# A change to a kernel

A Trainium2 kernel in Tile for eight cores. Each change is traced through the code before it is run; then its result is given, and at the end why.

## The inputs

The reference program's inputs, by name, type and shape, before any split over the cores:

~~~text
x: bfloat16 [2, 128, 64, 64]
L0_conv_gn_w: bfloat16 [128]
L0_conv_gn_b: bfloat16 [128]
L0_conv_w_qkv: bfloat16 [384, 128]
L0_conv_b_qkv: bfloat16 [384]
L0_conv_w_proj: bfloat16 [128, 128]
L0_conv_b_proj: bfloat16 [128]
L1_ffn_sigma: bfloat16 [16]
L1_ffn_phi: bfloat16 [4096, 16]
L1_ffn_M_u: bfloat16 [4, 3, 128, 128]
L1_ffn_M_phi_plus: bfloat16 [4, 16, 128, 128]
L1_ffn_M_phi_minus: bfloat16 [4, 16, 128, 128]
L1_ffn_log_weights: bfloat16 [4]
L1_ffn_gumbel: bfloat16 [4]
~~~

## The kernel

This version passes the check below.

~~~python
import numpy as np
import ml_dtypes
import concourse.bass as bass
from concourse import mybir
BF = mybir.dt.bfloat16
F32 = mybir.dt.float32
U32 = mybir.dt.uint32
AF = mybir.ActivationFunctionType
OP = mybir.AluOpType
GROUP = [list(range(8))]
def input_shard_spec():
    return {}
def _tables():
    bf = ml_dtypes.bfloat16
    tb = {}
    dh, h, w = 64, 64, 64
    inv = 1.0 / 10000.0 ** (np.arange(0, dh, 2, dtype=np.float32) / dh)
    fh = np.arange(h, dtype=np.float32)[:, None] * inv[None, :]
    fh_ = np.broadcast_to(fh[:, None, :], (h, w, 32))
    fw_ = np.broadcast_to(fh[None, :, :], (h, w, 32))
    fr = np.concatenate([fh_, fw_], axis=-1).reshape(h * w, dh)
    tb["cs"] = np.stack([np.repeat(t, 2, axis=1).T for t in (np.cos(fr), np.sin(fr))]).astype(bf)
    ident = np.eye(128)
    R = np.zeros((128, 128))
    for j in range(64):
        R[2 * j, 2 * j + 1] = -1
        R[2 * j + 1, 2 * j] = 1
    J = np.zeros((128, 128))
    for p in range(64):
        J[p, 64 + p] = -1
        J[64 + p, p] = 1
    E32 = np.zeros((128, 32))
    I64 = np.zeros((128, 64))
    for q in range(128):
        x = q % 32
        E32[q, 15 - x // 2 + 16 * (x % 2)] = 1
        I64[q, q % 64] = 1
    perm = np.arange(128).reshape(2, 4, 16).transpose(1, 0, 2).reshape(128)
    E16 = np.eye(16)[np.arange(128) % 16]
    tb["mats"] = np.concatenate([ident, R.T, J.T[:, perm], E32, I64, ident[:, perm], E16], axis=1).astype(bf)
    g = np.zeros((128, 128), np.float32)
    for c in range(128):
        g[c, (c // 4) * 4:(c // 4) * 4 + 4] = 0.25 / 8
    tb["gmat"] = g
    f = np.arange(32)
    th = 2 * np.pi * (f[:, None] + 0.5) * np.arange(33)[None, :] / 64
    dft = np.stack([np.cos(th), -np.sin(th)], -1)
    tb["dft"] = np.stack([dft[4 * r:4 * r + 4, :32].transpose(1, 0, 2).reshape(256) for r in range(8)]).astype(bf)
    idf = []
    for r in range(8):
        a = np.stack([np.cos(th), -np.sin(th)], 0)[:, :, 4 * r:4 * r + 4] / 32
        idf.append(np.broadcast_to(a.reshape(1, 2, 1, 128), (4, 2, 16, 128)).reshape(128, 128))
    tb["idft"] = np.stack(idf).astype(np.float32).astype(bf)
    cm = np.zeros((8, 32, 2, 4, 2))
    for r in range(8):
        for half in range(2):
            t = th[4 * r:4 * r + 4, 1:33] if half == 0 else th[4 * r:4 * r + 4, 0:32]
            cm[r, :, half, :, 0] = np.cos(t).T
            cm[r, :, half, :, 1] = -np.sin(t).T
        cm[r, 31, 0] = 0
    tb["cm"] = cm.reshape(8, 32, 16).astype(bf)
    sel = np.zeros((8, 32, 32, 2))
    for r in range(1, 8):
        sel[r, 30, 4 * r - 1, 0] = 1
        sel[r, 31, 4 * r - 1, 1] = 1
    tb["sel"] = sel.reshape(8, 32, 64).astype(bf)
    m = np.zeros((4, 4096))
    for i, fr_ in enumerate((1, 2, 4, 8)):
        m[i, :4096 // fr_] = 1
    tb["mask"] = m.astype(bf)
    return tb
def kernel(tc, ins, outs):
    nc = tc.nc
    out = outs[0]
    tb = {k: nc.inline_tensor(v, name="tb_" + k) for k, v in _tables().items()}
    xin = ins["x"]
    V, S, G, T_, Y = nc.vector, nc.scalar, nc.gpsimd, nc.tensor, nc.sync
    SC = float(1.0 / np.sqrt(32.0))
    pid = nc.sync.partition_id()
    PADF = 128
    DEN_LO, DEN_HI, VAR_LO = 2.0 ** -40, 2.0 ** 60, 1e-3
    dsk = nc.dram_tensor("dsk", [2, PADF + 128 * 128], BF)
    with tc.sbuf_pool(name="cst", bufs=1) as cst, \
         tc.sbuf_pool(name="big", bufs=4) as big, \
         tc.sbuf_pool(name="kvp", bufs=1) as kvp, \
         tc.sbuf_pool(name="wk", bufs=1) as wk, \
         tc.sbuf_pool(name="rot", bufs=2) as rot, \
         tc.sbuf_pool(name="pp", bufs=4) as pp, \
         tc.psum_pool(name="ps", bufs=2) as psS, \
         tc.psum_pool(name="pm", bufs=2) as psM, \
         tc.psum_pool(name="pa", bufs=1) as psA:
        def stile():
            return psS.tile([128, 1024], F32, name="S")
        def pm(shape=None, dt=F32):
            return psM.tile(shape or [128, 512], dt, name="pm")
        pcv = pm
        x_sb, xo_raw = [], []
        mats = cst.tile([128, 624], BF, name="mats")
        gmat = cst.tile([128, 128], F32, name="gmat")
        wq = cst.tile([128, 3, 128], BF, name="wq")
        wp = cst.tile([128, 128], BF, name="wp")
        vecs = cst.tile([128, 6], BF, name="vecs")
        xf = [xin[b].rearrange("c h w -> c (h w)") for b in range(2)]
        xo = [cst.tile([128, 512], BF, name=f"xo{b}") for b in range(2)]
        for b in range(2):
            Y.dma_start(out=xo[b][:], in_=xf[b][:, bass.ds(pid * 512, 512)])
        S.dma_start(out=mats[:], in_=tb["mats"][:, :])
        S.dma_start(out=wq[:], in_=ins["L0_conv_w_qkv"].rearrange("(t o) c -> o t c", o=128))
        S.dma_start(out=gmat[:], in_=tb["gmat"][:, :])
        S.dma_start(out=vecs[:, 0:1], in_=ins["L0_conv_gn_w"].rearrange("(c o) -> c o", o=1))
        S.dma_start(out=vecs[:, 1:2], in_=ins["L0_conv_gn_b"].rearrange("(c o) -> c o", o=1))
        S.dma_start(out=vecs[:, 2:5], in_=ins["L0_conv_b_qkv"].rearrange("(t c) -> c t", c=128))
        x0 = big.tile([128, 4096], BF, name="b8")
        rt = [big.tile([128, 4096], BF, name="b8") for _ in range(2)]
        cs_o = cst.tile([128, 2, 512], BF, name="cs_o")
        Y.dma_start(out=cs_o[:], in_=tb["cs"][:, :, bass.ds(pid * 512, 512)].rearrange("t c n -> c t n"))
        bp = cst.tile([1, 128], BF, name="bp")
        for lo, hi in ((0, 512), (512, 1536), (1536, 2560), (2560, 4096)):
            Y.dma_start(out=x0[:, lo:hi], in_=xf[0][:, lo:hi])
            for i in range(2):
                Y.dma_start(out=rt[i][:, lo:hi], in_=tb["cs"][i, :, lo:hi])
            if lo == 512:
                Y.dma_start(out=wp[:], in_=ins["L0_conv_w_proj"][:, :])
                Y.dma_start(out=bp[:], in_=ins["L0_conv_b_proj"].rearrange("(o c) -> o c", o=1))
        x1 = big.tile([128, 4096], BF, name="b8")
        Y.dma_start(out=x1[:], in_=xf[1])
        x_sb = [x0, x1]
        ident = mats[:, 0:128]
        rT = mats[:, 128:256]
        jT = mats[:, 256:384]
        e32 = mats[:, 384:416]
        i64 = mats[:, 416:480]
        identP = mats[:, 480:608]
        e16 = mats[:, 608:624]
        ones = cst.tile([128, 128], BF, name="ones")
        V.memset(ones[:], 1.0)
        zer = cst.tile([128, 128], BF, name="zer")
        V.memset(zer[:], 0.0)
        cb = cst.tile([128, 4], F32, name="cb")
        V.memset(cb[:, 0:1], 1e-6)
        V.memset(cb[:, 1:2], 1e-5)
        V.memset(cb[:, 2:3], -128.0)
        S.preload_act_table_set("natural_log_exp_and_others")
        wT = cst.tile([128, 6, 128], BF, name="wT")
        bias = cst.tile([128, 4], F32, name="bias")
        p = pm()
        T_.matmul(p[:, 0:256], lhsT=wq[:, 0, :], rhs=mats[:, 0:256], start=True, stop=True)
        T_.matmul(p[:, 256:512], lhsT=wq[:, 1, :], rhs=mats[:, 0:256], start=True, stop=True)
        V.tensor_copy(wT[:, 0:4, :], p[:].rearrange("p (a b) -> p a b", a=4))
        p = pcv()
        T_.matmul(p[:, 0:2], lhsT=rT, rhs=vecs[:, 2:4], start=True, stop=True)
        V.tensor_copy(bias[:, 0:4:2], vecs[:, 2:4])
        V.tensor_copy(bias[:, 1:4:2], p[:, 0:2])
        def late_weights():
            p = pcv()
            T_.matmul(p[:, 0:128], lhsT=wq[:, 2, :], rhs=ident, start=True, stop=True)
            V.tensor_copy(wT[:, 4, :], p[:, 0:128])
            yield
            p = pcv()
            T_.matmul(p[:, 0:128], lhsT=wp[:], rhs=ident, start=True, stop=True)
            V.tensor_copy(wT[:, 5, :], p[:, 0:128])
            yield
            yield
            p = pcv()
            T_.matmul(p[0:1, 0:128], lhsT=vecs[:, 4:5], rhs=wT[:, 5, :], start=True, stop=True)
            V.tensor_tensor(be[:], p[0:1, 0:128], bp[:], op=OP.add)
        be = cst.tile([1, 128], BF, name="be")
        def rsqrt_ln(dst, var, bias_ap, scale=1.0):
            S.activation(out=dst, in_=var, func=AF.Ln, bias=bias_ap, scale=scale)
            S.activation(out=dst, in_=dst, func=AF.Exp, scale=-0.5)
        def gather(dst, src):
            with tc.collective(replica_groups=GROUP, shared_outs=[dst], sems=1) as cc:
                (recv,) = cc.sems
                cc.remote_dma_broadcast_einops(dst, src, remote_sem=recv, repeat="R p f -> S p R f")
                cc.wait_inc(recv, 16, acquire=[dst])
        def gn_stats():
            bs = wk.tile([128, 2, 6], F32, name="bs")
            own = cst.tile([128, 2, 2], F32, name="own")
            every = cst.tile([128, 8, 4], F32, name="every")
            mv = cst.tile([128, 6, 2], F32, name="mv")
            for b in range(2):
                V.bn_stats(bs[:, b, :], xo[b][:])
                V.bn_aggr(own[:, b, :], bs[:, b, :])
                V.scalar_tensor_tensor(own[:, b, 1:2], own[:, b, 0:1], own[:, b, 0:1], own[:, b, 1:2], op0=OP.mult, op1=OP.add)
            gather(every[:], own[:].rearrange("p a b -> p (a b)"))
            V.tensor_reduce(mv[:, 0:2, :].rearrange("p k b -> p b k"), every[:].rearrange("p r (b k) -> p b k r", b=2), axis=mybir.AxisListType.X, op=OP.add)
            p = pm()
            T_.matmul(p[:, 0:4], lhsT=gmat[:], rhs=mv[:, 0:2, :].rearrange("p a b -> p (a b)"), start=True, stop=True)
            V.tensor_copy(mv[:, 0:2, :].rearrange("p a b -> p (a b)"), p[:, 0:4])
            mean, ex2 = mv[:, 0, :], mv[:, 1, :]
            V.tensor_tensor(mv[:, 2, :], mean, mean, op=OP.mult)
            V.tensor_tensor(mv[:, 2, :], mv[:, 2, :], ex2, op=OP.subtract)
            n = 4.0 * 4096.0
            rsqrt_ln(mv[:, 3, :], mv[:, 2, :], cb[:, 0:1], scale=-n / (n - 1.0))
            V.tensor_tensor(mv[:, 4, :], mv[:, 3, :], vecs[:, 0:1].to_broadcast([128, 2]), op=OP.mult)
            V.tensor_tensor(mv[:, 5, :], mean, mv[:, 4, :], op=OP.mult)
            V.tensor_tensor(mv[:, 5, :], mv[:, 5, :], vecs[:, 1:2].to_broadcast([128, 2]), op=OP.subtract)
            for b in range(2):
                stat[b] = (mv[:, 4, b:b + 1], mv[:, 5, b:b + 1])
        def norm_own(b):
            after(V.tensor_scalar(xo[b][:], xo[b][:], stat[b][0], stat[b][1], op0=OP.mult, op1=OP.subtract))
        stat, kvs, qs = {}, {}, {}
        last = [None]
        def after(inst):
            if last[0] is not None:
                tc.add_manual_dep(inst.ins, last[0].ins.name, mybir.DependencyInfo(mybir.DependencyClass.NoSync, mybir.DependencyReason.DATA), reason="order")
        def rope(dst, xsl, wi, bi, cs, sn):
            n = xsl.free_size()
            pk, pr = pm()[:, 0:n], pm()[:, 0:n]
            T_.matmul(pk, lhsT=wT[:, wi, :], rhs=xsl, start=True, stop=True)
            T_.matmul(pr, lhsT=wT[:, wi + 1, :], rhs=xsl, start=True, stop=True)
            t1 = rot.tile([128, 512], BF, name="t1")
            t2 = rot.tile([128, 512], BF, name="t2")
            V.scalar_tensor_tensor(t1[:, 0:n], pk, bias[:, bi:bi + 1], cs, op0=OP.add, op1=OP.mult)
            V.scalar_tensor_tensor(t2[:, 0:n], pr, bias[:, bi + 1:bi + 2], sn, op0=OP.add, op1=OP.mult)
            last[0] = V.tensor_tensor(dst, t1[:, 0:n], t2[:, 0:n], op=OP.add)
        def prep_q(b, lo=0, hi=512):
            if lo == 0:
                qs[b] = wk.tile([128, 512], BF, name=f"q{b}")
                kvs[b] = kvp.tile([128, 2, 4096], BF, name=f"kv{b}")
            rope(qs[b][:, lo:hi], xo[b][:, lo:hi], 0, 0, cs_o[:, 0, lo:hi], cs_o[:, 1, lo:hi])
        def prep_k(b, c, lo=0, hi=512):
            A, nB = stat[b]
            sl = slice(c * 512 + lo, c * 512 + hi)
            xs = x_sb[b][:, sl]
            after(V.tensor_scalar(xs, xs, A, nB, op0=OP.mult, op1=OP.subtract))
            rope(kvs[b][:, 0, sl], xs, 2, 2, rt[0][:, sl], rt[1][:, sl])
        def prep_v(b, c):
            sl = slice(c * 512, (c + 1) * 512)
            pv = pm()
            for i in range(4):
                T_.matmul(pv[:, i * 128:(i + 1) * 128], lhsT=x_sb[b][:, c * 512 + i * 128:c * 512 + (i + 1) * 128], rhs=wT[:, 4, :], start=True, stop=True)
            V.tensor_copy(kvs[b][:, 1, sl], pv[:])
        def ln_stats(src, mv, rs, i0, i1, tag):
            st = wk.tile([128, 4, 6], F32, name=f"ls{tag}")
            for i in range(i0, i1):
                V.bn_stats(st[:, i, :], src[:, i, :])
            for i in range(i0, i1):
                V.bn_aggr(mv[:, i, :], st[:, i, :])
        def ln_apply(src, dst, mv, rs, i0, i1):
            for i in range(i0, i1):
                V.tensor_scalar(dst[:, i, 0:128], src[:, i, :], mv[:, i, 0:1], rs[:, i:i + 1], op0=OP.subtract, op1=OP.mult)
        def transpose_to(dst, src, i0, i1):
            n = (i1 - i0) * 128
            pt = pm([128, n], BF)
            for i in range(i0, i1):
                T_.transpose(pt[:, (i - i0) * 128:(i - i0 + 1) * 128], src[:, i, 0:128], ident)
            V.tensor_copy(dst, pt[:])
        def burst(n):
            p = pm()
            for _ in range(n):
                T_.matmul(p[:, 0:480], lhsT=zer[:], rhs=mats[:, 0:480], start=True, stop=True)
        def warm(acc, n=1):
            for _ in range(n):
                for h in range(4):
                    T_.matmul(acc[32 * h:32 * h + 32, 0:256], lhsT=zer[:, 0:32], rhs=mats[:, 0:256], start=False, stop=False, skip_group_check=True, tile_position=(0, 32 * h))
        def job0(b, half, u, box, mrow=None):
            hp, s0 = u % 2, (u // 2) * 2
            def qk():
                sp = stile()
                for j in range(2):
                    for h2 in range(2):
                        h = 2 * hp + h2
                        T_.matmul(sp[:, h2 * 512 + j * 256:h2 * 512 + j * 256 + 256], lhsT=kvs[b][32 * h:32 * h + 32, 0, (s0 + j) * 128:(s0 + j + 1) * 128], rhs=qs[b][32 * h:32 * h + 32, half * 256:half * 256 + 256], start=True, stop=mrow is None)
                        if mrow is not None:
                            T_.matmul(sp[:, h2 * 512 + j * 256:h2 * 512 + j * 256 + 256], lhsT=ones[32 * h:32 * h + 1, :], rhs=mrow[32 * h:32 * h + 1, 0:256], start=False, stop=True, tile_position=(32 * h, 0))
                box[u] = sp
            def ex():
                P = pp.tile([128, 1024], BF, name="P")
                S.activation(out=P[:], in_=box[u][:], func=AF.Exp, scale=SC)
                box[u] = P
            def av():
                if u == 1:
                    cur[0] = box["acc"] = psA.tile([128, 512], F32, name="acc")
                    T_.matmul(box["acc"][:], lhsT=zer[:, 0:128], rhs=wT[:, 0:4, :].rearrange("p a b -> p (a b)"), start=True, stop=False, skip_group_check=True)
                if hp == 0:
                    return
                acc = box["acc"]
                if busy[0] == 0:
                    warm(acc, 1 if dense[0] else 2)
                for j in range(2):
                    s = s0 + j
                    for dn in range(2):
                        for h in range(4):
                            P = box[u - 1 + h // 2]
                            lh = ones[:, 0:32] if dn else kvs[b][:, 1, s * 128 + 32 * h:s * 128 + 32 * h + 32]
                            T_.matmul(acc[32 * h:32 * h + 32, dn * 256:dn * 256 + 256], lhsT=lh, rhs=P[:, (h % 2) * 512 + j * 256:(h % 2) * 512 + j * 256 + 256], start=False, stop=(s == 31 and dn == 1), skip_group_check=True, tile_position=(0, 32 * h))
                if u == 31:
                    box["o"] = wk.tile([128, 512], F32, name="o0")
                    V.tensor_copy(box["o"][:], acc[:])
            return qk, ex, av
        def post0(b, half, box, res):
            o = box["o"]
            if half == 0:
                res["ok"] = wk.tile([128, 4], F32, name=f"ok{b}")
            ok = res["ok"]
            ck = rot.tile([128, 256], F32, name="t1")
            V.tensor_scalar(ck[:], o[:, 256:512], DEN_LO, DEN_HI, op0=OP.max, op1=OP.min)
            V.tensor_tensor(ck[:], ck[:], o[:, 256:512], op=OP.is_equal)
            V.tensor_reduce(ok[:, half:half + 1], ck[:], axis=mybir.AxisListType.X, op=OP.min)
            yield
            yield
            yield
            S.activation(out=o[:, 256:512], in_=o[:, 256:512], func=AF.Ln)
            S.activation(out=o[:, 256:512], in_=o[:, 256:512], func=AF.Exp, scale=-1.0)
            if busy[0] == 0:
                warm(cur[0], 4)
            yield
            a = wk.tile([128, 256], BF, name="a0")
            V.tensor_tensor(a[:], o[:, 0:256], o[:, 256:512], op=OP.mult)
            yield
            yield
            if half == 0:
                res["t"] = wk.tile([128, 4, 128], F32, name="t")
                res["n1"] = wk.tile([128, 2, 516], BF, name="n1")
                res["mv"] = wk.tile([128, 4, 2], F32, name=f"lma{b}")
                res["rs"] = wk.tile([128, 4], F32, name=f"lra{b}")
                res["n1T"] = wk.tile([128, 512], BF, name="n1T")
                V.memset(res["n1"][:, :, 256:516], 1.0)
            t, mv, rs = res["t"], res["mv"], res["rs"]
            i0, i1 = 2 * half, 2 * half + 2
            pt = pm([128, 2, 128])
            for i in range(2):
                sl = slice(i * 128, (i + 1) * 128)
                xl = slice(half * 256 + i * 128, half * 256 + (i + 1) * 128)
                T_.matmul(pt[:, i, :], lhsT=a[:, sl], rhs=wT[:, 5, :], start=True, stop=False)
                T_.matmul(pt[:, i, :], lhsT=xo[b][:, xl], rhs=ident, start=False, stop=False)
                T_.matmul(pt[:, i, :], lhsT=ones[0:1, :], rhs=be[:], start=False, stop=True)
            V.tensor_copy(t[:, i0:i1, :], pt[:])
            ln_stats(t, mv, rs, i0, i1, f"a{b}")
            yield
            yield
            yield
            rsqrt_ln(rs[:, i0:i1], mv[:, i0:i1, 1], cb[:, 1:2])
            nn = res["n1"][:, half, 256:516].rearrange("p (a b) -> p a b", a=2)
            V.tensor_scalar(nn[:, :, 129], mv[:, i0:i1, 1], VAR_LO, ok[:, half:half + 1], op0=OP.is_ge, op1=OP.mult)
            for i in range(2):
                V.tensor_scalar(nn[:, i, 0:128], t[:, i0 + i, :], mv[:, i0 + i, 0:1], rs[:, i0 + i:i0 + i + 1], op0=OP.subtract, op1=OP.mult)
            yield
            yield
            transpose_to(res["n1"][:, half, 0:256], nn, 0, 2)
            G.tensor_copy(res["n1T"][:, half * 256:half * 256 + 256], res["n1"][:, half, 0:256])
            res[f"a{half}"] = wk.tile([128, 8, 516], BF, name=f"n1all{half}")
            gather(res[f"a{half}"][:], res["n1"][:, half, :])
        def job1(b, u, box, res, mrow=None):
            half, r = u // 8, u % 8
            def qk():
                ps = stile()
                al = res[f"a{half}"]
                for j in range(2):
                    T_.matmul(ps[:, j * 512:(j + 1) * 512], lhsT=al[:, r, j * 128:(j + 1) * 128], rhs=res["n1T"][:], start=True, stop=mrow is None)
                    if mrow is not None:
                        T_.matmul(ps[:, j * 512:(j + 1) * 512], lhsT=ones[0:1, :], rhs=mrow[0:1, :], start=False, stop=True)
                box[u] = ps
            def ex():
                P = pp.tile([128, 1024], BF, name="P")
                S.activation(out=P[:], in_=box[u][:], func=AF.Exp, bias=-128.0 if mrow is None else 0.0)
                box[u] = P
            def av():
                if u == 0:
                    box["acc"] = [psA.tile([128, 3, 129], F32, name="acc" if b else "cv"), pm([128, 129])]
                    T_.matmul(box["acc"][0][:].rearrange("p a b -> p (a b)"), lhsT=zer[:, 0:128], rhs=wT[:, 0:4, :].rearrange("p a b -> p (a b)")[:, 0:387], start=True, stop=False, skip_group_check=True)
                a3, a1 = box["acc"]
                al, P = res[f"a{half}"], box[u]
                for j in range(2):
                    for i in range(4):
                        last = u == 15 and j == 1
                        T_.matmul(a3[:, i, :] if i < 3 else a1[:], lhsT=P[:, j * 512 + i * 128:j * 512 + (i + 1) * 128], rhs=al[:, r, 256 + j * 130:256 + j * 130 + 129], start=(i == 3 and u == 0 and j == 0), stop=(last and i >= 2), skip_group_check=True)
                if u == 15:
                    t1 = wk.tile([128, 4, 128], F32, name="t1f")
                    rr = wk.tile([128, 4], F32, name="r1")
                    V.reciprocal(rr[:, 0:3], a3[:, :, 128])
                    V.reciprocal(rr[:, 3:4], a1[:, 128:129])
                    for i in range(4):
                        src = a3[:, i, 0:128] if i < 3 else a1[:, 0:128]
                        V.scalar_tensor_tensor(t1[:, i, :], src, rr[:, i:i + 1], res["t"][:, i, :], op0=OP.mult, op1=OP.add)
                    box["t1"] = t1
            return qk, ex, av
        okp = cst.tile([128, 4], F32, name="okp")
        okf = cst.tile([1, 1], U32, name="okf")
        def agree():
            okb = rot.tile([128, 1], BF, name="okb")
            V.tensor_reduce(okb[:], okp[:], axis=mybir.AxisListType.X, op=OP.min)
            p = pm()
            T_.matmul(p[0:1, 0:1], lhsT=okb[:], rhs=ones[:, 0:1], start=True, stop=True)
            V.tensor_scalar(okf[:], p[0:1, 0:1], 127.5, None, op0=OP.is_lt)
        def max0(b, half):
            mc = wk.tile([128, 2, 4, 8], F32, name="mO")
            mb = wk.tile([128, 2, 4], BF, name="U")
            for i in range(2):
                for h in range(4):
                    for c in range(8):
                        p = pm()
                        T_.matmul(p[:], lhsT=qs[b][32 * h:32 * h + 32, half * 256 + i * 128:half * 256 + i * 128 + 128], rhs=kvs[b][32 * h:32 * h + 32, 0, c * 512:(c + 1) * 512], start=True, stop=True)
                        V.tensor_reduce(mc[:, i, h, c:c + 1], p[:], axis=mybir.AxisListType.X, op=OP.max)
            V.tensor_reduce(mb[:], mc[:], axis=mybir.AxisListType.X, op=OP.max)
            row = rot.tile([128, 512], BF, name="t2")
            V.memset(row[:], 0.0)
            for h in range(4):
                p = pm()
                for i in range(2):
                    T_.matmul(p[32 * h:32 * h + 1, i * 128:(i + 1) * 128], lhsT=mb[:, i, h:h + 1], rhs=ident, start=True, stop=True, tile_position=(0, 32 * h))
                V.tensor_scalar(row[32 * h:32 * h + 1, 0:256], p[32 * h:32 * h + 1, 0:256], -1.0, None, op0=OP.mult)
            return row
        def max1(res):
            mc = wk.tile([128, 4, 8], F32, name="mO")
            mb = wk.tile([128, 4], BF, name="U")
            for i in range(4):
                for c in range(8):
                    p = pm()
                    for half in range(2):
                        T_.matmul(p[:, half * 256:half * 256 + 256], lhsT=res["n1T"][:, i * 128:(i + 1) * 128], rhs=res[f"a{half}"][:, c, 0:256], start=True, stop=True)
                    V.tensor_reduce(mc[:, i, c:c + 1], p[:], axis=mybir.AxisListType.X, op=OP.max)
            V.tensor_reduce(mb[:], mc[:], axis=mybir.AxisListType.X, op=OP.max)
            row = rot.tile([128, 512], BF, name="t2")
            p = pm()
            for i in range(4):
                T_.matmul(p[0:1, i * 128:(i + 1) * 128], lhsT=mb[:, i:i + 1], rhs=ident, start=True, stop=True)
            V.tensor_scalar(row[0:1, :], p[0:1, :], -1.0, None, op0=OP.mult)
            return row
        def guarded():
            def run(js):
                for j in js:
                    for part in j:
                        part()
            Y.dma_start(out=xo[0][:], in_=xf[0][:, bass.ds(pid * 512, 512)])
            Y.dma_start(out=xo[1][:], in_=xf[1][:, bass.ds(pid * 512, 512)])
            for b in range(2):
                x_sb[b] = big.tile([128, 4096], BF, name="b8")
                Y.dma_start(out=x_sb[b][:], in_=xf[b])
                for i in range(2):
                    rt[i] = big.tile([128, 4096], BF, name="b8")
                    Y.dma_start(out=rt[i][:], in_=tb["cs"][i])
                norm_own(b)
                prep_q(b)
                for c in range(8):
                    prep_k(b, c)
                    prep_v(b, c)
                res = {}
                for half in range(2):
                    row, box = max0(b, half), {}
                    run([job0(b, half, s, box, row) for s in range(32)])
                    drain(post0(b, half, box, res))
                row, box = max1(res), {}
                run([job1(b, u, box, res, row) for u in range(16)])
                drain(post1(b, box, res))
                drain(stu(b, res, True))
        def post1(b, box, res):
            t1 = box["t1"]
            mv = wk.tile([128, 4, 2], F32, name="lmb")
            rs = wk.tile([128, 4], F32, name="lrb")
            ln_stats(t1, mv, rs, 0, 4, "b")
            yield
            yield
            yield
            rsqrt_ln(rs[:], mv[:, :, 1], cb[:, 1:2])
            n2 = wk.tile([128, 4, 128], BF, name="n2")
            ln_apply(t1, n2, mv, rs, 0, 4)
            res["aN2"] = wk.tile([128, 8, 512], BF, name="aN2")
            gather(res["aN2"][:], n2[:].rearrange("p a b -> p (a b)"))
            for half in range(2):
                al = res[f"a{half}"][:, :, 256:516].rearrange("p r (a c) -> p r a c", a=2)[:, :, :, 129]
                V.tensor_reduce(okp[:, 2 * b + half:2 * b + half + 1], al, axis=mybir.AxisListType.XY, op=OP.min)
            t1b = wk.tile([128, 4, 128], BF, name="t1b")
            G.tensor_copy(t1b[:], t1[:])
            yield
            yield
            res["t1T"] = wk.tile([128, 512], BF, name="t1T")
            transpose_to(res["t1T"][:], t1b, 0, 4)
            res["n2T"] = wk.tile([128, 514], BF, name="n2T")
            transpose_to(res["n2T"][:, 2:514], n2, 0, 4)
        spc, tmat = [], []
        def stu_prep():
            lg = cst.tile([1, 8], F32, name="lg")
            lb = cst.tile([1, 8], BF, name="lb")
            mx = cst.tile([1, 8], F32, name="mx")
            mi = cst.tile([1, 8], U32, name="mi")
            Y.dma_start(out=lb[:, 0:4], in_=ins["L1_ffn_log_weights"].rearrange("(o c) -> o c", o=1))
            Y.dma_start(out=lb[:, 4:8], in_=ins["L1_ffn_gumbel"].rearrange("(o c) -> o c", o=1))
            ph = big.tile([32, 128, 16], BF, name="b8")
            Y.dma_start(out=ph[:], in_=ins["L1_ffn_phi"].rearrange("(m r) k -> m r k", m=32))
            sg = cst.tile([32, 16], BF, name="sg")
            sgf = cst.tile([32, 16], F32, name="sgf")
            Y.dma_start(out=sg[:], in_=ins["L1_ffn_sigma"].rearrange("(o k) -> o k", o=1).to_broadcast([32, 16]))
            V.memset(lg[:], -3.0e38)
            after(V.tensor_tensor(lg[:, 0:4], lb[:, 0:4], lb[:, 4:8], op=OP.add))
            V.max_with_indices(mx[:], mi[:], lg[:])
            idx = nc.sync.value_load(mi[0:1, 0:1], min_val=0, max_val=3)
            mp = big.tile([128, 16, 128], BF, name="b8")
            mm = big.tile([128, 16, 128], BF, name="b8")
            Y.dma_start(out=mp[:], in_=ins["L1_ffn_M_phi_plus"][bass.ds(idx, 1)].rearrange("a k d e -> d (a k) e"))
            Y.dma_start(out=mm[:], in_=ins["L1_ffn_M_phi_minus"][bass.ds(idx, 1)].rearrange("a k d e -> d (a k) e"))
            mu = cst.tile([128, 3, 128], BF, name="mu")
            Y.dma_start(out=mu[:], in_=ins["L1_ffn_M_u"][bass.ds(idx, 1)].rearrange("a k d e -> d (a k) e"))
            mk = cst.tile([128, 512], BF, name="mk")
            msrc = tb["mask"][bass.ds(idx, 1), bass.ds(pid * 512, 512)]
            Y.dma_start(out=mk[:], in_=msrc.to_broadcast([128, 512]))
            W = cst.tile([128, 16, 2, 128], BF, name="W")
            spc.extend([W, mu, mk])
            G.tensor_tensor(W[:, :, 0, :], mp[:], mm[:], op=OP.add)
            G.tensor_tensor(W[:, :, 1, :], mp[:], mm[:], op=OP.subtract)
            for _ in range(6):
                yield
            S.activation(out=sgf[:], in_=sg[:], func=AF.Ln)
            S.activation(out=sgf[:], in_=sgf[:], func=AF.Exp, scale=0.25)
            V.tensor_tensor(ph[:], ph[:], sgf[:].unsqueeze(1).to_broadcast([32, 128, 16]), op=OP.mult)
            cm = cst.tile([32, 16], BF, name="cm")
            Y.dma_start(out=cm[:], in_=tb["cm"][bass.ds(pid, 1)].rearrange("a m n -> (a m) n"))
            ext = big.tile([16, 2, 16, 64], BF, name="b8")
            for _ in range(10):
                yield
            for ch in range(4):
                yield
                p = pm()
                T_.matmul(p[0:16, :], lhsT=cm[:], rhs=ph[:, ch * 32:(ch + 1) * 32, :].rearrange("m r k -> m (r k)"), start=True, stop=True)
                for eo in range(2):
                    V.tensor_copy(ext[:, eo, :, ch * 16:(ch + 1) * 16], p[0:16, :].rearrange("p (i two k) -> p two k i", two=2, k=16)[:, eo])
            for eo in range(2):
                for half in range(2):
                    dst = bass.AP(dsk, eo * (PADF + 16384) + PADF + half * 64, [[2048, 8], [128, 16], [1, 64]])
                    Y.dma_start(out=dst, in_=ext[8 * half:8 * half + 8, eo, :, :])
            zpad = bass.AP(dsk, 0, [[PADF + 16384, 2], [1, PADF]])
            Y.dma_start(out=zpad, in_=zer[0:2, 0:PADF])
            Tt = cst.tile([128, 2, 4, 16, 2, 64], BF, name="Tt")
            for f in range(4):
                for slot in range(2):
                    tmp = big.tile([128, 2, 16, 128], BF, name="b8")
                    for par in range(2):
                        eo = slot if par == 0 else 1 - slot
                        sh = 1 if (par == 1 and slot == 0) else 0
                        src = bass.AP(dsk, eo * (PADF + 16384) + PADF + f * 4096 - sh - 63, [[1, 64], [1, 4096]])
                        Y.dma_start(out=tmp[64 * par:64 * par + 64].rearrange("p a b c -> p (a b c)"), in_=src)
                    V.tensor_copy(Tt[:, slot, f].rearrange("p k c x -> p c k x"), tmp[:, :, :, 64:128])
            spc.append(Tt)
        def tr_prep():
            dc = cst.tile([128, 256], BF, name="dc")
            Y.dma_start(out=dc[:], in_=tb["dft"][bass.ds(pid, 1), :].to_broadcast([128, 256]))
            D = cst.tile([128, 32, 258], BF, name="D")
            for j in range(32):
                G.tensor_tensor(D[:, j, 0:256].rearrange("p (f x) -> p f x", x=32), e32.unsqueeze(1).to_broadcast([128, 8, 32]), dc[:, 8 * j:8 * j + 8].unsqueeze(2).to_broadcast([128, 8, 32]), op=OP.mult)
            Y.dma_start(out=D[96:128, :, 256:258], in_=tb["sel"][bass.ds(pid, 1)].rearrange("a q (j x) -> (a q) j x", x=2))
            ic = cst.tile([128, 128], BF, name="ic")
            Y.dma_start(out=ic[:], in_=tb["idft"][bass.ds(pid, 1)].rearrange("a c n -> (a c) n"))
            I = cst.tile([128, 128, 16], BF, name="I")
            for j in range(4):
                G.tensor_tensor(I[:, 32 * j:32 * j + 32, :], e16.unsqueeze(1).to_broadcast([128, 32, 16]), ic[:, 32 * j:32 * j + 32].unsqueeze(2).to_broadcast([128, 32, 16]), op=OP.mult)
            tmat.extend([D, I])
        def stu(b, res, tail):
            (W, mu, mk, Tt), (D, I) = spc, tmat
            t1T, n2T, aN2 = res["t1T"], res["n2T"], res["aN2"]
            ev = [0]
            def evac(dst, src):
                ev[0] += 1
                if (tail or mode[0]) and ev[0] % 2 == 0:
                    S.activation(out=dst, in_=src, func=AF.Copy)
                else:
                    V.tensor_copy(dst, src)
            U = wk.tile([128, 8, 2, 4, 16], BF, name="U")
            def dft(groups, tiles):
                for j in range(32):
                    for g, pt in zip(groups, tiles):
                        n = 258 if g == 3 else 256
                        T_.matmul(pt[:, 0:n], lhsT=aN2[32 * g:32 * g + 32, j // 4, (j % 4) * 128:(j % 4 + 1) * 128], rhs=D[32 * g:32 * g + 32, j, 0:n], start=(j == 0), stop=(j == 31), tile_position=(32 * g, 0))
                    if j % 4 == 3 and j < 31:
                        yield "hold"
                for g, pt in zip(groups, tiles):
                    evac(U[:, :, :, 3 - g, :], pt[:, 0:256].rearrange("p (f e x) -> p f e x", f=8, e=2))
                    if g == 3:
                        V.tensor_copy(n2T[:, 0:2], pt[:, 256:258])
                yield
            if tail:
                sa, sb = stile(), stile()
                yield from dft((0, 1, 2, 3), (sa[:, 0:512], sa[:, 512:1024], sb[:, 0:512], sb[:, 512:1024]))
            else:
                yield from dft((0, 1), (pm(), pm()))
                yield from dft((2, 3), (pm(), pm()))
                yield
            mO = wk.tile([128, 4, 2, 128], BF, name="mO")
            aO = kvp.tile([128, 4, 8, 256], BF, name=f"kv{b}")
            zt = {}
            def proj2(f, st):
                c, kk = st // 4, (st % 4) * 2
                kh, k0 = kk // 4, (kk % 4) * 2
                if c == 0 and kk % 4 == 0:
                    zt[f, kh] = big.tile([128, 8, 2, 2, 128], BF, name="b8")
                z = zt[f, kh]
                wide = (tail and (f > 0 or st % 3 < 2)) or (not tail and mode[0])
                if wide:
                    sp = stile()
                    ps = [sp[:, 0:512], sp[:, 512:1024]]
                else:
                    ps = [pm()[:], pm()[:]]
                for u in range(2):
                    k = 2 * (kk + u)
                    T_.matmul(ps[u][0:64, :], lhsT=U[:, 2 * f + c, 0, :, :].rearrange("p a b -> p (a b)"), rhs=W[:, k:k + 2, 0:2, :], start=True, stop=True, tile_position=(0, 0))
                    T_.matmul(ps[u][64:128, :], lhsT=U[:, 2 * f + c, 1, :, :].rearrange("p a b -> p (a b)"), rhs=W[:, k:k + 2, ::-1, :], start=True, stop=True, tile_position=(0, 64))
                if wide:
                    evac(z[:, k0:k0 + 4, :, c, :], sp[:].rearrange("p (k s e) -> p k s e", k=4, s=2))
                else:
                    for u in range(2):
                        evac(z[:, k0 + 2 * u:k0 + 2 * u + 2, :, c, :], ps[u].rearrange("p (k s e) -> p k s e", k=2, s=2))
            accs = {}
            def conv4(f, st):
                slot, k4 = st // 4, (st % 4) * 4
                if st == 0:
                    accs[f] = psA.tile([128, 2, 2, 128], F32, name="cv")
                for k in range(k4, k4 + 4):
                    for c in range(2):
                        T_.matmul(accs[f][64 * c:64 * c + 64, slot, :, :], lhsT=Tt[:, slot, f, k, c, :], rhs=zt[f, k // 8][:, k % 8, slot, :, :], start=(k == 0), stop=(k == 15), tile_position=(0, 64 * c))
                if st == 7:
                    ab = rot.tile([128, 2, 2, 128], BF, name="ab")
                    evac(ab[:], accs[f][:])
                    accs[f] = ab
            def comb(f):
                po = pm([128, 2, 128])
                T_.matmul(po[:], lhsT=identP, rhs=accs[f][:, :, 0, :], start=True, stop=False)
                T_.matmul(po[:], lhsT=jT, rhs=accs[f][:, :, 1, :], start=False, stop=True)
                V.tensor_copy(mO[:, f, :, :], po[:])
                gather(aO[:, f], mO[:, f].rearrange("p b c -> p (b c)"))
            for f in range(5):
                for st in range(8):
                    busy[0] = f
                    if f < 4:
                        proj2(f, st)
                    if f > 0:
                        conv4(f - 1, st)
                    if st == 1 and f > 1:
                        comb(f - 2)
                    yield
            comb(3)
            yield "park"
            acc = psA.tile([128, 4, 64, 2], F32, name="cv")
            for i in range(3):
                T_.matmul(acc[:].rearrange("p a b c -> p (a b c)"), lhsT=mu[:, i, :], rhs=n2T[:, 2 - i:514 - i], start=(i == 0), stop=False, skip_group_check=True)
            sy = [stile(), stile()]
            for f in range(4):
                for r in range(8):
                    fg, ct = 4 * r + f, r % 2
                    for g in range(4):
                        T_.matmul(sy[g // 2][64 * ct:64 * ct + 64, (g % 2) * 512:(g % 2) * 512 + 256], lhsT=I[32 * g:32 * g + 32, 4 * fg:4 * fg + 4, :].rearrange("p a b -> p (a b)"), rhs=aO[32 * g:32 * g + 32, f, r, :], start=(f == 0 and r < 2), stop=(f == 3 and r >= 6), tile_position=(32 * g, 64 * ct), skip_group_check=True)
                yield
            ys = [wk.tile([128, 2, 256], BF, name=f"ys{h}") for h in range(2)]
            V.tensor_copy(ys[0][:], sy[0][:].rearrange("p (a b) -> p a b", a=2)[:, :, 0:256])
            S.activation(out=ys[1][:], in_=sy[1][:].rearrange("p (a b) -> p a b", a=2)[:, :, 0:256], func=AF.Copy)
            yield
            for g in range(4):
                for slot in range(2):
                    T_.matmul(acc[:, :, 16 * g:16 * g + 16, slot], lhsT=ys[g // 2][:, g % 2, slot * 128:slot * 128 + 128], rhs=i64, start=False, stop=(g == 3 and slot == 1), skip_group_check=True)
            ao = wk.tile([128, 2, 8, 256], BF, name="n1all0")
            def finish(half):
                sl = slice(256 * half, 256 * half + 256)
                o = wk.tile([128, 256], BF, name=f"oT{half}")
                V.tensor_tensor(o[:], acc[:, 2 * half:2 * half + 2].rearrange("p a b c -> p (a b c)"), mk[:, sl], op=OP.mult)
                V.tensor_tensor(o[:], o[:], t1T[:, sl], op=OP.add)
                gather(ao[:, half], o[:])
                Y.dma_start(out=out[b].rearrange("c (r q) w -> c r (q w)", r=8)[:, :, sl], in_=ao[:, half])
            finish(0)
            finish(1)
        def drain(g):
            for _ in g:
                pass
        mode = [0]
        busy = [0]
        dense = [0]
        cur = [None]
        res = [{}, {}]
        box0 = {(b, h): {} for b in range(2) for h in range(2)}
        box1 = [{}, {}]
        jobs, at = [], {}
        def add(js):
            i = len(jobs)
            jobs.extend(js)
            return i
        def when(i, g):
            at.setdefault(i, []).append(g)
        def units(*fs):
            for f in fs:
                f()
                yield
        add([job0(0, 0, s, box0[0, 0]) for s in range(32)])
        def noop():
            pass
        at[22] = []
        for n in (1, 2, 3, 4, 5, 6, 7, 8, 9):
            when(n, units(lambda: warm(box0[0, 0]["acc"], 2)))
        when(26, units(lambda: prep_q(0, 256, 512)))
        for c in range(1, 8):
            when(max(0, 4 * c - 6), units(lambda c=c: prep_k(0, c), noop, lambda c=c: prep_v(0, c)))
        i = add([job0(0, 1, s, box0[0, 1]) for s in range(32)])
        when(i, lambda: post0(0, 0, box0[0, 0], res[0]))
        when(i + 42, stu_prep)
        when(i + 6, units(lambda: norm_own(1), noop, lambda: prep_q(1)))
        for c in range(8):
            when(i + 10 + 4 * c, units(lambda c=c: prep_k(1, c), noop, lambda c=c: prep_v(1, c)))
        i = add([job0(1, 0, s, box0[1, 0]) for s in range(16)])
        when(i, lambda: post0(0, 1, box0[0, 1], res[0]))
        add([job1(0, u, box1[0], res[0]) for u in range(16)])
        i = add([job0(1, 0, s, box0[1, 0]) for s in range(16, 32)])
        when(i, lambda: post1(0, box1[0], res[0]))
        i = add([job0(1, 1, s, box0[1, 1]) for s in range(32)])
        when(i, lambda: post0(1, 0, box0[1, 0], res[1]))
        FILL = i - 6
        n0 = len(jobs)
        jobs1 = [job1(1, u, box1[1], res[1]) for u in range(16)]
        fill, act, hold = None, [], False
        with tc.manual_schedule(engines={mybir.EngineType.PE, mybir.EngineType.Activation}):
            burst(6)
            gn_stats()
            norm_own(0)
            burst(6)
            prep_q(0, 0, 256)
            prep_k(0, 0, 0, 256)
            jobs[0][0]()
            jobs[1][0]()
            lw = late_weights()
            prep_k(0, 0, 256, 512)
            next(lw)
            prep_v(0, 0)
            tr_prep()
            at[22].append(lw)
            def step(i):
                nonlocal fill, act, hold
                dense[0] = 8 <= i < 26 or 42 <= i < 72
                for g in at.get(i, []):
                    act.append(g() if callable(g) else g)
                if not hold:
                    for g in list(act):
                        try:
                            next(g)
                        except StopIteration:
                            act.remove(g)
                if fill is not None:
                    try:
                        hold = next(fill) == "hold"
                    except StopIteration:
                        fill, hold = None, False
            for i in range(n0):
                if i == FILL:
                    fill = stu(0, res[0], False)
                jobs[i][1]()
                if i + 2 < n0:
                    jobs[i + 2][0]()
                jobs[i][2]()
                step(i)
            parked, last_phase = False, False
            def filler(n):
                nonlocal fill, hold, parked
                while fill is not None and not (parked and not last_phase) and (n > 0 or hold):
                    n -= 1
                    try:
                        got = next(fill)
                        hold = got == "hold"
                        parked = got == "park"
                    except StopIteration:
                        fill, hold = None, False
            mode[0] = 1
            filler(0)
            while act:
                step(-1)
            for _ in post0(1, 1, box0[1, 1], res[1]):
                filler(1)
            filler(2)
            mode[0] = 0
            jobs1[0][0]()
            jobs1[1][0]()
            for i in range(16):
                jobs1[i][1]()
                if i + 2 < 16:
                    jobs1[i + 2][0]()
                jobs1[i][2]()
            mode[0] = 1
            last_phase = True
            g = post1(1, box1[1], res[1])
            for _ in range(5):
                next(g)
                filler(1)
            n = [0]
            while fill is not None:
                n[0] += 1
                filler(1)
            print("left", n[0])
            drain(g)
            agree()
            drain(stu(1, res[1], True))
        flag = nc.values_load(okf[0:1, 0:1], min_val=0, max_val=1)
        with tc.If(flag > 0):
            guarded()
~~~

## The check

Each version is built for the chip and then run in the instruction-level simulator with its race detector on. The run must end, and the outputs must be finite and agree with the reference within bounds. A version can fail by a data race, a semaphore race, a deadlock, NaN or inf, wrong values, a read of memory that it has not written, or a refusal by the build. The simulator fills memory that was never written with NaN and refuses most reads of bytes that still belong to an earlier tile. Tile gives a tile its slot at its first write; tiles of one tag take their slots in the order in which the code first writes them, while other ready work may be reordered; a deadlock over slots is found when the kernel is built. The race detector takes semaphore waits and drains, with what follows from them, as order. Queue order serves between TensorE's matmuls and transposes, except in the row-tile case below; on another engine it does not order a compute instruction's write after an earlier compute instruction's read, whatever the distance. It also counts as data races, when nothing orders them, two engines on one PSUM bank and 32-partition quadrant, reads included; two matmuls from different row tiles of one tiling mode into one bank and quadrant; and two Pool instructions in which different Q7 cores both read or both write the same 16 partitions, the cores being counted from each operand's start partition. A wait on an engine's compute instruction covers its earlier compute instructions. Most reads of SBUF or PSUM bytes last written under another tensor's name are refused, padding included.

## Change 1, to the kernel above

~~~diff
--- before.py
+++ after.py
@@ -465,9 +465,9 @@
             G.tensor_copy(t1b[:], t1[:])
             yield
             yield
-            res["t1T"] = wk.tile([128, 512], BF, name="t1T")
+            res["t1T"] = wk.tile([128, 512], BF, name=f"t1T{b}")
             transpose_to(res["t1T"][:], t1b, 0, 4)
-            res["n2T"] = wk.tile([128, 514], BF, name="n2T")
+            res["n2T"] = wk.tile([128, 514], BF, name=f"n2T{b}")
             transpose_to(res["n2T"][:, 2:514], n2, 0, 4)
         spc, tmat = [], []
         def stu_prep():
@@ -759,7 +759,6 @@
                 step(-1)
             for _ in post0(1, 1, box0[1, 1], res[1]):
                 filler(1)
-            filler(2)
             mode[0] = 0
             jobs1[0][0]()
             jobs1[1][0]()
@@ -769,19 +768,22 @@
                     jobs1[i + 2][0]()
                 jobs1[i][2]()
             mode[0] = 1
-            last_phase = True
             g = post1(1, box1[1], res[1])
             for _ in range(5):
                 next(g)
                 filler(1)
-            n = [0]
+            while not parked:
+                filler(1)
+            drain(g)
+            tail = stu(1, res[1], True)
+            for _ in range(8):
+                next(tail)
+            last_phase = True
             while fill is not None:
-                n[0] += 1
                 filler(1)
-            print("left", n[0])
-            drain(g)
+                next(tail)
             agree()
-            drain(stu(1, res[1], True))
+            drain(tail)
         flag = nc.values_load(okf[0:1, 0:1], min_val=0, max_val=1)
         with tc.If(flag > 0):
             guarded()
~~~

### Trace

1. The diff, in order.
 - In `post1`, tags `t1T` and `n2T` become `t1T{b}` and `n2T{b}`. Two wk tags (bufs=1) become four.
 - `filler(2)` after the `post0(1, 1, ...)` loop goes.
 - `last_phase = True` moves later.
 - The counter and its print go. `while not parked: filler(1)` and `drain(g)` come in.
 - `tail = stu(1, res[1], True)` is created and stepped 8 times. Then the rest of `fill` (`stu(0)`) alternates with `next(tail)`, one step each. `agree()` and `drain(tail)` follow.
 - Shared by the two generators: PSUM tags `S` (bufs=2, two banks each), `pm` (bufs=2) and `cv` (bufs=1); SBUF tags `U`, `mO`, `ab`, `ys0`, `ys1`, `n1all0`, `oT0`, `oT1` and `b8`.

2. New names: does each reader see bytes written under its own name? `stu` takes `t1T, n2T, aN2 = res["t1T"], res["n2T"], res["aN2"]` from its own `res`. `transpose_to` writes `n2T` columns 2 to 513, and `V.tensor_copy(n2T[:, 0:2], pt[:, 256:258])` writes 0 and 1. `stu(0)` still has to read `n2T0` in its `mu` matmuls and `t1T0` in `finish`, and the split tags keep those alive past `post1(1)`. Growth is 1024 + 1028 bytes per partition before padding, too small to pursue a total.

3. Does `while not parked` end? The yields of `stu(0)`, not tail: each `dft` call gives 7 holds (j = 3, 7, ..., 27) plus one, so 16 for two calls. One more yield follows, then 5 x 8 = 40 in the `f`/`st` loop, and the 58th yield is "park". The main loop starts it at `FILL = i - 6` and runs 38 steps, so it stands inside the `proj2` loop. If `while act` adds no steps, `post0(1, 1)` yields 3+1+2+3+2 = 11 times, giving 49, and five more in the `post1` loop give 54. Four further `filler(1)` calls reach "park", where `parked = got == "park"` ends the loop. Removing `filler(2)` only moves two steps. How many `step(-1)` calls the `act` loop makes is not counted here. The generator has 20 steps between 38 and the park, and `stu_prep`, started long before, should be exhausted by then.

4. Is `g` exhausted soundly before `tail` reads from it? `post1` yields 3+2 = 5 times; the loop takes five, and `drain(g)` performs both `transpose_to` calls. `stu(1)` is a generator whose body first runs at `next(tail)`, after that, so `res["t1T"]`, `res["n2T"]` and `res["aN2"]` all exist. The `aN2` slot was last read for batch 0 by the two `dft` calls, long finished.

5. The eight early `next(tail)`. `U` takes the slot of `stu(0)`'s `U`, whose last reader was `proj2(3, 7)`, already issued. `sa, sb = stile(), stile()` take both `S` slots. The `dft` holds are seven and its closing yield is the eighth, reached after all four `evac` calls. So `sa` and `sb` have had their last access when the eight steps end, and their release waits on nothing later in program order.

6. The loop, trip 1, `filler(1)`. `last_phase` is True, so the park guard lets the generator go. It makes `acc` on tag `cv`, whose previous owner `accs[3]` was evacuated before the park, and `sy = [stile(), stile()]`. At f = 0 the loops over r and g write `sy[g // 2]` for g = 0..3, so both `sy[0]` and `sy[1]` are first written now. They occupy both `S` slots once `sa` and `sb` are released. The generator yields with f = 1, 2, 3 still to come.

7. Trip 1, `next(tail)`. Step 9 of `tail` creates `mO` and `aO` and runs `proj2(0, 0)`. There `wide = (tail and (f > 0 or st % 3 < 2))` is True at st = 0, so `sp = stile()` asks for a third live `S` tile. Its first write is `T_.matmul(ps[u][0:64, :], ...)`. Which slot can it get? Only one freed by `sy[0]` or `sy[1]`.

8. When is `sy[0]` freed? Its last accessor is `V.tensor_copy(ys[0][:], sy[0][:]...)`; for `sy[1]` it is the `S.activation` into `ys[1]`. Both stand after the f = 3 trip, in `filler` call 5. In between, `sy` receives the f = 1, 2, 3 matmuls from calls 2, 3 and 4, the accumulation stopping at `f == 3 and r >= 6`. All of those are written in the code after the `proj2(0, 0)` matmul of trip 1.

9. Could TensorE run the f = 1..3 matmuls first and so break the knot? The whole passage is inside `tc.manual_schedule(engines={mybir.EngineType.PE, mybir.EngineType.Activation})`, so PE instructions keep the written order. The Trainium skill's account of the TensorE queue has only LDWEIGHTS pulled ahead; matmuls start and complete in program order. So the `proj2(0, 0)` matmul waits for `sy[0]`'s release, the release waits for the `ys[0]` copy, and that copy waits for matmuls queued behind `proj2(0, 0)`. The cycle is closed and does not depend on timing.

10. Does the unmodified order avoid this? There `fill` ran to its end, so both `sy` tiles were evacuated before `stu(1)` asked for any `stile()`. Before the park, `wide` under `mode[0]` also uses `S`, but no `sy` is alive then. The overlap is new.

11. Remaining places. `cv` would be requested by `tail` in `conv4(0, 0)` at f = 1. The loop gives `tail` six steps (f = 0, st = 0..5) while `fill` needs six calls (four f trips, `ys`, the finish), so `cv` would be free by then. The non-wide trips st = 2 and 5 use `pm`, which `stu(0)` does not touch after the park. `oT`, `ys` and `n1all0` are first written by `tail` only after `fill` has ended.

12. Weighing: the single fault found is the `S` tag with two slots held by `sy` while an in-order PE reaches a third `S` tile. It is met on every schedule and while slots are assigned, before any value is computed. Nothing printed suggests an earlier refusal. Forecast: a deadlock over PSUM slots, found at the build.

Verdict before the run: it deadlocks (chance of passing: 4 in 100).

### Result

The version deadlocked.

~~~text
concourse.bass_interp.DeadlockException: Deadlock detected!
Tile S_4631 (needed by I-4632, InstMatmult from kernel.py::595) is waiting for a slot of tag 'S' (without tag= or offset=, a tile's tag is its name) of pool 'ps' (bufs=2); all of that tag's slots are held by S_4594, S_4595.
If the tiles on a line above must be live at the same time, raise bufs= for their tag or give some of them another tag.
Core 0, ins I-4633, InstMatmult from kernel.py::596 deadlocked waiting for instruction I-4632, InstMatmult from kernel.py::595 to start in instruction I-4633
Core 0, ins I-4634, InstMatmult from kernel.py::595 deadlocked waiting for instruction I-4633, InstMatmult from kernel.py::596 to start in instruction I-4634
Core 0, ins I-4634, InstMatmult from kernel.py::595 deadlocked waiting for instruction I-4632, InstMatmult from kernel.py::595 to start in instruction I-4634
Core 0, ins I-4635, InstMatmult from kernel.py::596 deadlocked waiting for instruction I-4633, InstMatmult from kernel.py::596 to start in instruction I-4635
Core 0, ins I-4635, InstMatmult from kernel.py::596 deadlocked waiting for instruction I-4632, InstMatmult from kernel.py::595 to start in instruction I-4635
Core 0, ins I-4636, InstTensorCopy from kernel.py::557 deadlocked waiting for instruction I-4633, InstMatmult from kernel.py::596 to complete in instruction I-4636
Core 0, ins I-4636, InstTensorCopy from kernel.py::557 deadlocked waiting for instruction I-4635, InstMatmult from kernel.py::596 to complete in instruction I-4636
Core 0, ins I-4636, InstTensorCopy from kernel.py::557 deadlocked waiting for instruction I-4632, InstMatmult from kernel.py::595 to complete in instruction I-4636
Core 0, ins I-4636, InstTensorCopy from kernel.py::557 deadlocked waiting for instruction I-4634, InstMatmult 
~~~

## Trying a fix

Steps 7 to 9 found this: `S_4594` and `S_4595` are the two `sy` tiles, `S_4631` is the `sp` of `proj2(0, 0)`, and I-4632 is its first matmul. The repair must keep the six tail trips beside `fill` off tag `S`; `pm` is free there.

~~~diff
--- before.py
+++ after.py
@@ -585,5 +585,5 @@
                     zt[f, kh] = big.tile([128, 8, 2, 2, 128], BF, name="b8")
                 z = zt[f, kh]
-                wide = (tail and (f > 0 or st % 3 < 2)) or (not tail and mode[0])
+                wide = (tail and (f > 0 or st > 5)) or (not tail and mode[0])
                 if wide:
                     sp = stile()
~~~

After the park `fill` takes six calls: four f trips, the `ys` copies and the finish. The tail trips beside them are st = 0 to 5, now on two `pm` tiles each, evacuated at once. The first `stile()` follows at st = 6, with both `sy` evacuated. Tag `cv` is wanted only at f = 1. SBUF adds up to about 205,000 of some 213,000 bytes per partition. A fault hidden behind the deadlock in the new overlap is the remaining risk, and a small one. Chance of passing: 88 in 100.

The patched version passed the check.

The pass confirms that the build no longer deadlocks and that no second fault showed; the patched version was not run on a chip. It cures the fault and keeps the overlap, but gives up wide `S` tiles at st = 0, 1, 3, 4 in every `tail` call, `guarded()` included. "must keep the six tail trips" overstates: the fifth trip follows the `ys` copies, so only the first four meet held slots.

## Why change 1 failed

The first write of a tile waits for a slot. When that write stands in a fixed engine order, the release of the slot must not depend on anything behind it in that order. In this code `psS` has bufs=2, and `manual_schedule` covers PE. Before the change the same lines were safe because `stu(0)` ran to its end, both `sy` tiles copied out, before `stu(1)` asked for its first `stile()`.

On a chip. The build stops while the instructions are being ordered, so no program exists and nothing reaches a chip.

The trace in hindsight. Steps 6 to 9 decided it, and they hold. Recounted and holding: 16 + 1 + 40 yields put the park at 58; 38 + 11 + 5 = 54 leaves four calls; `dft` in `tail` yields eight times; `fill` needs six calls after the park. Step 3 left the `while act` count open. It matters, because `step` does not set `parked`: had `act` taken 20 steps, the park would have been passed unseen and `while not parked` would not end. The count is 0: the last entry, `post0(1, 0)`, joins at job 112 and, with the holds counted, is exhausted at job 132 of 0 to 143. The patched version keeps the `t1T{b}` and `n2T{b}` split and the interleaving, which settles the doubts of steps 2, 4 and 11 in the simulator.

To carry over. When two generators that share a PSUM tag are interleaved under a manual PE order, count the tiles of that tag live at each yield. Where a further tile is first written while all slots are held, check that the release of a slot does not depend on an instruction that stands behind that first write in the manual order.
